# Max-score pass widened to the full 34-row operands, with zeroed maximum rows loaded for each batch and the constant rows loaded earlier

A Trainium2 kernel in raw Bass, reviewed for correctness before it was run.

## The reference

~~~python
import numpy as np
import jax
import jax.numpy as jnp
def _softmax(x, axis=-1):
    return jax.nn.softmax(x, axis=axis)
def _gelu(x):
    return jax.nn.gelu(x, approximate=True)
def _silu(x):
    return jax.nn.silu(x)
def _sigmoid(x):
    return jax.nn.sigmoid(x)
def _layernorm(x, axis=-1, eps=1e-05):
    m = jnp.mean(x, axis=axis, keepdims=True)
    v = jnp.var(x, axis=axis, keepdims=True)
    return (x - m) / jnp.sqrt(v + eps)
def _scatter_add(tgt, idx, src, axis=0):
    return tgt.at[idx].add(src)
def _segment_sum(src, seg, n):
    return jax.ops.segment_sum(src, seg, n)
kernel_name = 'mk_prb_d1_jaxref_r8_e23d6b'
def setup_inputs(seed: int=0):
    np.random.seed(seed)
    _w = jnp.asarray
    def _L0_attn_setup():
        import jax, jax.numpy as jnp
        import numpy as np
        HIDDEN = 128
        HEADS = 16
        HEAD = HIDDEN // HEADS
        def _ternary_weight(key, shape):
            g = jax.random.normal(key, shape, dtype=jnp.float32)
            return jnp.where(jnp.abs(g) < 0.6, 0.0, jnp.sign(g)).astype(jnp.float32)
        def _tlin(x, w, s, b):
            return jnp.einsum('bsh,oh->bso', x, w) * s + b
        key = jax.random.key(seed)
        ks = jax.random.split(key, 10)
        x = jax.random.normal(ks[0], (2, 256, HIDDEN), dtype=jnp.float32)
        d = {'x': x}
        names = ['q', 'k', 'v', 'o']
        for i, n in enumerate(names):
            d[f'w_{n}'] = _ternary_weight(ks[1 + i], (HIDDEN, HIDDEN))
            d[f's_{n}'] = jnp.float32(0.02)
            d[f'b_{n}'] = jax.random.normal(ks[5 + i], (HIDDEN,), dtype=jnp.float32) * 0.02
        return d
    _L0_attn_in = _L0_attn_setup()
    def _L0_ffn_setup():
        import jax, jax.numpy as jnp
        import numpy as np
        import math
        D_IN = 128
        FEATURES = (512, 512, 128)
        BATCH, SEQ = (8, 256)
        def _conn_dense(kernel_bool, x):
            w = jnp.where(kernel_bool, jnp.float32(1.0), jnp.float32(-1.0))
            return x @ w
        key = jax.random.key(seed)
        kx, kk0, kk1, kk2 = jax.random.split(key, 4)
        x = jax.random.normal(kx, (BATCH, SEQ, D_IN), dtype=jnp.float32)
        k0 = jax.random.randint(kk0, (2 * D_IN, FEATURES[0]), 0, 2).astype(jnp.bool_)
        k1 = jax.random.randint(kk1, (FEATURES[0], FEATURES[1]), 0, 2).astype(jnp.bool_)
        k2 = jax.random.randint(kk2, (FEATURES[1], FEATURES[2]), 0, 2).astype(jnp.bool_)
        s0 = jnp.asarray(1.0 / math.sqrt(2 * D_IN), dtype=jnp.float32)
        s1 = jnp.asarray(1.0 / math.sqrt(FEATURES[0]), dtype=jnp.float32)
        s2 = jnp.asarray(1.0 / math.sqrt(FEATURES[1]), dtype=jnp.float32)
        return {'x': x, 'k0': k0, 'k1': k1, 'k2': k2, 's0': s0, 's1': s1, 's2': s2}
    _L0_ffn_in = _L0_ffn_setup()
    _d = {'L0_attn_x': _L0_attn_in['x'], 'L0_attn_w_q': _L0_attn_in['w_q'], 'L0_attn_s_q': _L0_attn_in['s_q'], 'L0_attn_b_q': _L0_attn_in['b_q'], 'L0_attn_w_k': _L0_attn_in['w_k'], 'L0_attn_s_k': _L0_attn_in['s_k'], 'L0_attn_b_k': _L0_attn_in['b_k'], 'L0_attn_w_v': _L0_attn_in['w_v'], 'L0_attn_s_v': _L0_attn_in['s_v'], 'L0_attn_b_v': _L0_attn_in['b_v'], 'L0_attn_w_o': _L0_attn_in['w_o'], 'L0_attn_s_o': _L0_attn_in['s_o'], 'L0_attn_b_o': _L0_attn_in['b_o'], 'L0_ffn_k0': _L0_ffn_in['k0'], 'L0_ffn_k1': _L0_ffn_in['k1'], 'L0_ffn_k2': _L0_ffn_in['k2'], 'L0_ffn_s0': _L0_ffn_in['s0'], 'L0_ffn_s1': _L0_ffn_in['s1'], 'L0_ffn_s2': _L0_ffn_in['s2']}
    _x0 = _d['L0_attn_x']
    _d['L0_attn_x'] = jax.random.normal(jax.random.fold_in(jax.random.key(seed), 1), (16, 256, 128), dtype=_x0.dtype)
    del _x0
    return _d
def reference(L0_attn_x, L0_attn_w_q, L0_attn_s_q, L0_attn_b_q, L0_attn_w_k, L0_attn_s_k, L0_attn_b_k, L0_attn_w_v, L0_attn_s_v, L0_attn_b_v, L0_attn_w_o, L0_attn_s_o, L0_attn_b_o, L0_ffn_k0, L0_ffn_k1, L0_ffn_k2, L0_ffn_s0, L0_ffn_s1, L0_ffn_s2):
    def _L0_attn_ref(x, w_q, s_q, b_q, w_k, s_k, b_k, w_v, s_v, b_v, w_o, s_o, b_o):
        import jax, jax.numpy as jnp
        import numpy as np
        HIDDEN = 128
        HEADS = 16
        HEAD = HIDDEN // HEADS
        def _ternary_weight(key, shape):
            g = jax.random.normal(key, shape, dtype=jnp.float32)
            return jnp.where(jnp.abs(g) < 0.6, 0.0, jnp.sign(g)).astype(jnp.float32)
        def _tlin(x, w, s, b):
            return jnp.einsum('bsh,oh->bso', x, w) * s + b
        B, S, H = x.shape
        def split_heads(t):
            return t.reshape(B, S, HEADS, HEAD).transpose(0, 2, 1, 3)
        q = split_heads(_tlin(x, w_q, s_q, b_q))
        k = split_heads(_tlin(x, w_k, s_k, b_k))
        v = split_heads(_tlin(x, w_v, s_v, b_v))
        scores = jnp.einsum('bhqd,bhkd->bhqk', q, k) / jnp.sqrt(jnp.float32(HEAD))
        attn = jax.nn.softmax(scores, axis=-1)
        ctx = jnp.einsum('bhqk,bhkd->bhqd', attn, v)
        ctx = ctx.transpose(0, 2, 1, 3).reshape(B, S, H)
        return _tlin(ctx, w_o, s_o, b_o)
    def _L0_ffn_ref(x, k0, k1, k2, s0, s1, s2):
        import jax, jax.numpy as jnp
        import numpy as np
        import math
        D_IN = 128
        FEATURES = (512, 512, 128)
        BATCH, SEQ = (8, 256)
        def _conn_dense(kernel_bool, x):
            w = jnp.where(kernel_bool, jnp.float32(1.0), jnp.float32(-1.0))
            return x @ w
        h = jnp.concatenate([x, -x], axis=-1)
        h = s0 * _conn_dense(k0, h)
        h = jax.nn.relu(h) * 2
        h = s1 * _conn_dense(k1, h)
        h = jax.nn.relu(h) * 2
        h = s2 * _conn_dense(k2, h)
        return h
    x = L0_attn_x
    xn = _layernorm(x, axis=-1)
    x = x + _L0_attn_ref(xn, L0_attn_w_q, L0_attn_s_q, L0_attn_b_q, L0_attn_w_k, L0_attn_s_k, L0_attn_b_k, L0_attn_w_v, L0_attn_s_v, L0_attn_b_v, L0_attn_w_o, L0_attn_s_o, L0_attn_b_o) + _L0_ffn_ref(xn, L0_ffn_k0, L0_ffn_k1, L0_ffn_k2, L0_ffn_s0, L0_ffn_s1, L0_ffn_s2)
    return x
_drawn_inputs = setup_inputs
def setup_inputs(seed=0):
    import zlib
    import numpy as np
    out = dict(_drawn_inputs(seed))
    spreads = {}
    factors = {'L0_attn_w_q': 8.0,
     'L0_attn_b_q': 8.0,
     'L0_attn_w_k': 8.0,
     'L0_attn_b_k': 8.0,
     'L0_attn_w_v': 8.0,
     'L0_attn_b_v': 8.0,
     'L0_attn_w_o': 8.0,
     'L0_attn_b_o': 5.915}
    for name, (base, spread) in spreads.items():
        noise = np.random.default_rng([zlib.crc32(name.encode()), seed]).standard_normal(out[name].shape)
        drawn = base * np.exp(spread * noise) if base else spread * noise
        out[name] = jnp.asarray(drawn.astype(out[name].dtype))
    for name, factor in factors.items():
        out[name] = (out[name] * factor).astype(out[name].dtype)
    return out
~~~

## The kernel before

This version passed the check below.

Parts that the change does not touch are left out, as marked.

~~~python
import itertools
from contextlib import ExitStack
import concourse.bass as bass
from concourse import mybir
BATCH, SEQ, HID = 16, 256, 128
HEADS, DH = 16, 8
HALF = HEADS // 2
FEAT = 512
P = 128
TT = SEQ // P
FB = FEAT // P
PARTS = 2
ROWS = DH * PARTS * PARTS
MROWS = ROWS + PARTS
TILE = P // 2
COLS = HALF * SEQ
QUARTER = HALF // 2
HROWS = PARTS * QUARTER * TT
GROUP = 4
GROUPS = HEADS // GROUP
VC = 32
EPS = 1e-5
EXP_SCALE = float(DH) ** -0.5
X_UP = 2.0 ** 12
W0_DOWN = 2.0 ** -4
W1_DOWN = 2.0 ** -9
XN_MOST = 11.32
LEAST = 1e-15
K_UP = 2.0 ** 14
SCORE_UP = 2.0 ** 28
MAX_UP = 2.0 ** 14
FFN_SCALE = 2.0 * 2.0 * 2.0 / (X_UP * W0_DOWN * W1_DOWN)
LAST_STEP = BATCH + 2
WARM_START, WARM_FIRST_STEP = 16, 30
L2_LAG = 1
TURN = 32
BANK = {"qk": 0, "l0b": 0, "l1a": 0, "l0a": 1, "l1b": 1, "max1": 2, "l2": 2, "max0": 2, "o": 2}
class Step:
    def __init__(self, first):
        self.first = first
    def has(self, lag):
        return 0 <= self.first - lag < BATCH
    def batch(self, lag):
        return self.first - lag
    def par(self, lag):
        return self.batch(lag) % 2
    def third(self, lag):
        return self.batch(lag) % 3
    def wait(self, eng, sem, per_batch, lag, k):
# ... lines 50 to 59 left out
def build(nc, x, w4, bqkv, bo, sc7, k0, k1, k2, out):
    f32, bf16, f16, u8 = mybir.dt.float32, mybir.dt.bfloat16, mybir.dt.float16, mybir.dt.uint8
    ALU, ACT, AX = mybir.AluOpType, mybir.ActivationFunctionType, mybir.AxisListType
    q_scratch = nc.dram_tensor("q_scratch", (2 * DH, PARTS, HALF, SEQ), f16, kind="Internal").ap()
    k_scratch = nc.dram_tensor("k_scratch", (2 * DH, PARTS, HALF, SEQ), f16, kind="Internal").ap()
    with ExitStack() as ctx:
        def sb(name, shape, dt):
            return ctx.enter_context(nc.sbuf_tensor(name, shape, dt))
        def sem(name):
            return ctx.enter_context(nc.semaphore(name))
# ... lines 70 to 75 left out
        k2_sb = sb("k2_sb", [P, FB, HID], u8)
        w0d = sb("w0d", [P, FEAT], f16)
        w0 = sb("w0", [P, FEAT], f16)
        w1 = sb("w1", [P, FB, FEAT], f16)
        w2 = sb("w2", [P, FB, HID], f16)
        sc_down = sb("sc_down", [P, 3], f32)
        sgn = sb("sgn", [P, 8], f32)
        ffn_scale = sb("ffn_scale", [P, 1], f32)
        ident = sb("ident", [P, P], f32)
        ident16 = sb("ident16", [P, P], f16)
        ones_f32 = sb("ones_f32", [P, P], f32)
        w_abs = sb("w_abs", [P, 2, HID], f32)
# ... lines 88 to 101 left out
        minus_half = sb("minus_half", [P, TT], f32)
        rstd = sb("rstd", [P, TT], f32)
        xn = sb("xn", [P, TT, HID], f32)
        xres = [sb(f"xres{n}", [P, TT, HID], f32) for n in range(2)]
        xT = [sb(f"xT{n}", [P, SEQ], f32) for n in range(2)]
        xT_hi = [sb(f"xT_hi{n}", [P, SEQ], f16) for n in range(2)]
        xT_lo = [sb(f"xT_lo{n}", [P, SEQ], f16) for n in range(2)]
        qk = sb("qk", [P, 2, SEQ], f32)
        qk_part = sb("qk_part", [P, PARTS, 2, SEQ], f16)
        q_rows = [sb(f"q_rows{n}", [P, COLS], f16) for n in range(3)]
        k_rows = [sb(f"k_rows{n}", [P, COLS], f16) for n in range(3)]
        neg_max = sb("neg_max", [P, 2, 2, QUARTER, TT], f32)
        max_down = sb("max_down", [P, 2, QUARTER * TT], f32)
        max_part = sb("max_part", [P, 2, 2, PARTS, QUARTER, TT], f16)
        max_rows = [sb(f"max_rows{n}", [2 * HROWS, P], f16) for n in range(2)]
        v_ext = [sb(f"v_ext{n}", [P, TT, HEADS, VC], f32) for n in range(2)]
        r0_hi = sb("r0_hi", [P, FB, SEQ], f16)
        r0_lo = sb("r0_lo", [P, FB, SEQ], f16)
        r1_hi = sb("r1_hi", [P, FB, SEQ], f16)
        r1_lo = sb("r1_lo", [P, FB, SEQ], f16)
        ffn = [sb(f"ffn{n}", [P, TT, HID], f32) for n in range(2)]
        y = [sb(f"y{n}", [P, TT, HID], f32) for n in range(2)]
        ones = sb("ones", [PARTS, SEQ], f16)
        probs = [sb(f"probs{n}", [P, GROUP, TT, SEQ], f32) for n in range(2)]
        turned = sb("turned", [P, GROUPS, SEQ // TURN, VC], f32)
        rden = sb("rden", [P, GROUPS, SEQ // TURN], f32)
        ctxn = sb("ctxn", [P, SEQ // TURN, GROUPS, DH], f32)
        ctx_back = sb("ctx_back", [P, SEQ], f32)
        ctxT = sb("ctxT", [P, SEQ], f32)
        outs = [sb(f"outs{n}", [P, TT, HID], f32) for n in range(2)]
        def bank(name, count=1):
            return ctx.enter_context(nc.psum_tensor(name, [P, count * 2 * SEQ], f32))
        s_pair = bank("s_pair", 2)
        st_pair = bank("st_pair", 2)
        ctx_bank = bank("ctx_bank")
        work = [bank(f"work{n}") for n in range(3)]
        def max_pairs(s):
            return [s_pair] if s.has(2) else [s_pair, st_pair]
        def exp_pairs(s):
            return [st_pair] if s.has(1) else [st_pair, s_pair]
        def psum(name):
            return work[BANK[name]]
        attn_weights_loaded = sem("attn_weights_loaded")
        bo_loaded = sem("bo_loaded")
        ffn_weights_loaded = sem("ffn_weights_loaded")
        x_loaded = [sem(f"x_loaded{n}") for n in range(2)]
        hi_stored = sem("hi_stored")
        lo_stored = sem("lo_stored")
        rows_loaded = sem("rows_loaded")
        max_rows_loaded = [sem(f"max_rows_loaded{n}") for n in range(2)]
        out_stored = [sem(f"out_stored{n}") for n in range(2)]
        ident_zeroed = sem("ident_zeroed")
        ident_ready = sem("ident_ready")
        ones_ready = sem("ones_ready")
        ones_loaded = sem("ones_loaded")
        v_zeroed = sem("v_zeroed")
        v_ones_ready = sem("v_ones_ready")
# ... lines 159 to 189 left out
        v_psum = sem("v_psum")
        v_ready = sem("v_ready")
        l0_psum = sem("l0_psum")
        r0_hi_ready = sem("r0_hi_ready")
        r0_ready = sem("r0_ready")
        l1_psum = sem("l1_psum")
        r1_hi_ready = sem("r1_hi_ready")
        r1_ready = sem("r1_ready")
        l2_psum = sem("l2_psum")
        ffn_ready = sem("ffn_ready")
        y_ready = sem("y_ready")
        st_psum = sem("st_psum")
        probs_ready = sem("probs_ready")
        ctx_psum = sem("ctx_psum")
        ctx_turned = sem("ctx_turned")
        rden_ready = sem("rden_ready")
        ctxn_ready = sem("ctxn_ready")
        ctx_back_ready = sem("ctx_back_ready")
        ctxT_ready = sem("ctxT_ready")
        o_psum = sem("o_psum")
        out_ready = sem("out_ready")
        N_ATTN_DMAS = 3
        N_FFN_DMAS = 3
        LOADS = 16 * 6
        MAX_LOADS = 16 * 2
        block = ctx.enter_context(nc.Block())
        def split_xT(s, engine, eng):
            s.wait(eng, xT_copied, 2, 0, 2)
            s.wait(eng, l0_psum, 2, 2, 2)
            engine.tensor_tensor(xT_lo[s.par(0)][:, :], xT[s.par(0)][:, :], xT_hi[s.par(0)][:, :],
                                 ALU.subtract).then_inc(xT_split, 1)
        def split_qk(s, engine, eng):
            s.wait(eng, hi_ready, 1, 0, 1)
            s.wait(eng, lo_stored, 16 * 2, 1, 16 * 2)
            engine.tensor_tensor(qk_part[:, 1, :, :], qk[:, :, :], qk_part[:, 0, :, :], ALU.subtract
                                 ).then_inc(lo_ready, 1)
        @block.sync
        def _(sp):
            def step(s):
                if s.has(-1):
                    s.wait(sp, xn_ready, 1, 1, 1)
                    s.wait(sp, xres_ready, 1, 1, 1)
                    sp.dma_start(xin[s.par(-1)][:, :, :],
                                 x[s.batch(-1):s.batch(-1) + 1, :, :].rearrange("a (t p) c -> p (a t) c", p=P)
                                 ).then_inc(x_loaded[s.par(-1)], 16)
                if s.first == -1:
                    load_weights()
                if s.has(0):
                    s.wait(sp, rows_loaded, LOADS, 1, LOADS)
                    store_part(s, 0, hi_ready, hi_stored)
                if s.has(2):
                    s.wait(sp, max_rows_ready, 2, 2, 2)
                    store_max(s, 2, 1)
                if s.has(0):
                    store_part(s, 1, lo_ready, lo_stored)
                    s.wait(sp, st_psum, HALF, 3, HALF)
                    load_k_rows(s, 0, hi_stored)
                    load_k_rows(s, 1, lo_stored)
                    for par in range(2):
                        q_src = q_scratch[par * DH:(par + 1) * DH].rearrange("d (a x) e t -> (d a) x (e t)", x=1)
                        sp.dma_start(q_rows[s.third(0)][par * TILE:par * TILE + ROWS, :],
                                     q_src.to_broadcast([DH * PARTS, PARTS, COLS])).then_inc(rows_loaded, 16)
                if s.has(1):
                    s.wait(sp, max_rows_ready, 2, 1, 1)
                    store_max(s, 1, 0)
                if s.has(3):
                    s.wait(sp, out_ready, 1, 3, 1)
                    sp.dma_start(out[s.batch(3):s.batch(3) + 1, :, :].rearrange("a (t p) c -> p (a t) c", p=P),
                                 outs[s.par(3)][:, :, :]).then_inc(out_stored[s.par(3)], 16)
                if s.first == 0:
                    sp.wait_ge(ones_ready, 2)
                    for n in range(3):
                        for par in range(2):
                            sp.dma_start(k_rows[n][par * TILE + ROWS:par * TILE + MROWS, :],
                                         ones[:, :].rearrange("r (x t) -> r x t", x=1
                                                              ).to_broadcast([PARTS, HALF, SEQ])
                                         ).then_inc(ones_loaded, 16)
            def store_part(s, part, ready, stored):
                s.wait(sp, ready, 1, 0, 1)
                sp.dma_start(k_scratch[:, part], qk_part[:, part, 1, :]).then_inc(stored, 16)
                sp.dma_start(q_scratch[:, part], qk_part[:, part, 0, :]).then_inc(stored, 16)
            def load_k_rows(s, b, stored):
                s.wait(sp, stored, 32, 0, 32)
                for par in range(2):
                    first = par * TILE + b
                    k_src = k_scratch[par * DH:(par + 1) * DH, b:b + 1].rearrange("d x e t -> d x (e t)")
                    sp.dma_start(k_rows[s.third(0)][first:first + ROWS - b:PARTS, :],
                                 k_src.to_broadcast([DH, PARTS, COLS])).then_inc(rows_loaded, 16)
            def store_max(s, lag, half):
                for par in range(2):
                    sp.dma_start(q_rows[s.third(lag)][par * TILE + ROWS:par * TILE + MROWS,
                                                    half * COLS // 2:(half + 1) * COLS // 2],
                                 max_rows[half][par * HROWS:(par + 1) * HROWS, :]).then_inc(max_rows_loaded[half], 16)
            def load_weights():
                u32 = mybir.dt.uint32
                for dst, src, loaded in (
                        (w_sb[:, :, :], w4, attn_weights_loaded),
                        (sc_sb[:, :], sc7.to_broadcast([P, 7]), attn_weights_loaded),
                        (bqkv_sb[:, :], bqkv, attn_weights_loaded),
                        (k0_sb[:, :, :].bitcast(u32), k0.rearrange("(a p) f -> p a f", p=P), ffn_weights_loaded),
                        (k1_sb[:, :, :].bitcast(u32), k1.rearrange("(a p) f -> p a f", p=P), ffn_weights_loaded),
                        (k2_sb[:, :, :].bitcast(u32), k2.rearrange("(a p) f -> p a f", p=P), ffn_weights_loaded),
                        (bo_sb[:, 0, :], bo.to_broadcast([P, HID]), bo_loaded)):
                    sp.dma_start(dst, src).then_inc(loaded, 16)
            run_steps(sp, step)
            for n in range(2):
                sp.wait_ge(out_stored[n], 16 * BATCH // 2)
        @block.gpsimd
        def _(pool):
            def step(s):
                if s.has(2):
                    split_max(s, 2, 1)
                if s.has(0) and s.first != 0:
                    split_xT(s, nc.gpsimd, pool)
                if s.has(2):
                    s.wait(pool, ffn_ready, 1, 2, 1)
                    s.wait(pool, xres_ready, 1, 2, 1)
                    s.wait(pool, out_ready, 1, 4, 1)
                    nc.gpsimd.tensor_tensor(y[s.par(2)][:, :, :], ffn[s.par(2)][:, :, :], xres[s.par(2)][:, :, :],
                                            ALU.add).then_inc(y_ready, 1)
                if s.has(0):
                    residual(s)
                    if s.first != 0:
                        split_qk(s, nc.gpsimd, pool)
                if s.has(3):
                    s.wait(pool, rden_ready, 1, 3, 1)
                    s.wait(pool, ctx_turned, 2, 3, 2)
                    s.wait(pool, ctx_back_ready, 1, 4, 1)
                    nc.gpsimd.tensor_tensor(
                        ctxn[:, :, :, :].rearrange("p b g d -> p g b d"), turned[:, :, :, 0:DH],
                        rden[:, :, :].unsqueeze(3).to_broadcast([P, GROUPS, SEQ // TURN, DH]), ALU.mult
                        ).then_inc(ctxn_ready, 1)
                if s.has(1):
                    split_max(s, 1, 0)
                if s.first == 0:
                    for n in range(2):
                        nc.gpsimd.memset(v_ext[n][:, :, :, :], 0.0).then_inc(v_zeroed, 1)
                    pool.wait_ge(v_zeroed, 2)
                    for n in range(2):
                        nc.gpsimd.memset(v_ext[n][:, :, :, DH:DH + 1], 1.0).then_inc(v_ones_ready, 1)
                if s.has(-1):
                    s.wait(pool, meanvar_ready, TT, -1, TT)
                    nc.gpsimd.tensor_tensor(var_eps[:, :], meanvar[:, :, 1], eps[:, :], ALU.add
                                            ).then_inc(ln_pool_step, 1)
                    if s.first >= 0:
                        s.wait(pool, xT_psum, 1, 0, 1)
                        nc.gpsimd.tensor_tensor(xn[:, :, :], xin[s.par(-1)][:, :, :],
                                                meanvar[:, :, 0:1].to_broadcast([P, TT, HID]), ALU.subtract
                                                ).then_inc(xn_centred, 1)
                    s.wait(pool, ln_pool_step, 2, -1, 1)
                    nc.gpsimd.tensor_tensor(rstd[:, :], var_eps[:, :], minus_half[:, :], ALU.pow
                                            ).then_inc(ln_pool_step, 1)
                    if s.first >= 0:
                        s.wait(pool, ln_pool_step, 2, -1, 2)
                        s.wait(pool, xn_centred, 1, 0, 1)
                        nc.gpsimd.tensor_tensor(xn[:, :, :], xn[:, :, :],
                                                rstd[:, :].unsqueeze(2).to_broadcast([P, TT, HID]), ALU.mult
                                                ).then_inc(xn_ready, 1)
            def split_max(s, lag, half):
                full, part = neg_max[:, half], max_part[:, half]
                s.wait(pool, max_ready, HALF, lag, QUARTER * (half + 1))
                s.wait(pool, maxT_psum, 2, lag + 1, half + 1)
                nc.gpsimd.tensor_scalar(max_down[:, :, :], full.rearrange("p x h t -> p x (h t)"), 1.0 / MAX_UP, None,
                                        ALU.mult).then_inc(max_hi_ready, 1)
                nc.gpsimd.tensor_scalar(part[:, :, 0].rearrange("p x h t -> p x (h t)"),
                                        full.rearrange("p x h t -> p x (h t)"), 1.0 / MAX_UP, None, ALU.mult
                                        ).then_inc(max_hi_ready, 1)
                s.wait(pool, max_hi_ready, 4, lag, 2 * half + 2)
                nc.gpsimd.tensor_tensor(part[:, :, 1].rearrange("p x h t -> p x (h t)"), max_down[:, :, :],
                                        part[:, :, 0].rearrange("p x h t -> p x (h t)"), ALU.subtract
                                        ).then_inc(max_parts_ready, 1)
            def residual(s):
                if s.first == 0:
                    pool.wait_ge(bo_loaded, 16)
                s.wait_dma(pool, x_loaded, 0)
                s.wait(pool, y_ready, 1, 2, 1)
                nc.gpsimd.tensor_tensor(xres[s.par(0)][:, :, :], xin[s.par(0)][:, :, :],
                                        bo_sb[:, :, :].to_broadcast([P, TT, HID]), ALU.add
                                        ).then_inc(xres_ready, 1)
            nc.gpsimd.memset(minus_half[:, :], -0.5).then_inc(half_ready, 1)
            nc.gpsimd.memset(eps[:, :], EPS).then_inc(half_ready, 1)
            pool.wait_ge(half_ready, 2)
            nc.gpsimd.memset(ident[:, :], 0.0).then_inc(ident_zeroed, 1)
            nc.gpsimd.memset(ident16[:, :], 0.0).then_inc(ident_zeroed, 1)
            pool.wait_ge(ident_zeroed, 2)
            for m in (ident, ident16):
                nc.gpsimd.affine_select(out=m[:, :], in_=m[:, :], compare_op=ALU.not_equal, fill=1.0, base=0,
                                        pattern=[[-1, P]], channel_multiplier=1).then_inc(ident_ready, 1)
            nc.gpsimd.memset(ones[:, :], MAX_UP).then_inc(ones_ready, 1)
            nc.gpsimd.memset(ones_f32[:, :], 1.0).then_inc(ones_ready, 1)
            run_steps(pool, step)
        @block.scalar
        def _(act):
            def relu_hi(k, b, dst, ready):
                nc.scalar.activation(dst[:, 2 * k:2 * k + 2, :].rearrange("p m t -> p (m t)"), b[:, :],
                                     ACT.Relu).then_inc(ready, 1)
            def step(s):
                for j in range(HALF):
                    if s.has(2):
                        s.wait(act, st_psum, HALF, 2, j + 1)
                        if j % 2 == 0:
                            s.wait(act, ctx_psum, GROUPS, 2, j // 2 - 1)
                        pairs = exp_pairs(s)
                        nc.scalar.activation(
                            probs[j // 2 % 2][:, j % 2 * 2:j % 2 * 2 + 2, :, :].rearrange("p h k q -> p (h k q)"),
                            pairs[j % len(pairs)][:, :], ACT.Exp, scale=exp_scale[:, :]).then_inc(probs_ready, 1)
                    if j == 0 and s.has(0):
                        if s.first == 0:
                            act.wait_ge(rows_scale_ready, 3)
                        s.wait(act, qk_psum, 1, 0, 1)
                        s.wait(act, lo_ready, 1, 1, 1)
                        for n in range(2):
                            nc.scalar.activation(qk[:, n, :], work[0][:, n * SEQ:(n + 1) * SEQ], ACT.Identity,
# ... lines 403 to 411 left out
                    if j == 3 and s.has(1):
                        if s.first == 1:
                            act.wait_ge(w12_ready, 3)
                        s.wait(act, l2_psum, 1, 1, 1)
# ... lines 416 to 435 left out
                    if j == 7 and s.has(1):
                        s.wait(act, v_psum, 1, 1, 1)
                        s.wait(act, ctx_psum, GROUPS, 3, GROUPS)
                        if s.first == 1:
                            act.wait_ge(v_ones_ready, 2)
                        nc.scalar.activation(
# ... lines 442 to 450 left out
            def copy_max(s, lag, half):
                s.wait(act, maxT_psum, 2, lag, half + 1)
                s.wait(act, max_rows_loaded[half], MAX_LOADS, lag + 1, MAX_LOADS)
                src = psum(f"max{half}")[:, :].bitcast(f16)
                nc.scalar.activation(max_rows[half][:, :], src[0:2 * HROWS, 0:P], ACT.Copy
                                     ).then_inc(max_rows_ready, 1)
# ... lines 457 to 462 left out
        def _(dve):
# ... lines 464 to 472 left out
            def step(s):
                if s.first == -1:
                    token_stats(s)
                    dve.wait_ge(ln_step, TT)
# ... lines 477 to 484 left out
                    return
                if s.first == 0:
                    scale_signs()
                    row_scales()
                for j in range(HALF):
                    if s.has(1):
                        s.wait(dve, s_psum, HALF, 1, j + 1)
                        s.wait(dve, max_parts_ready, 2, 2, j // QUARTER + 1)
                        pairs = max_pairs(s)
                        nc.vector.tensor_reduce(out=neg_max[:, j // QUARTER, :, j % QUARTER, :],
                                                in_=pairs[j % len(pairs)][:, :].rearrange("p (x q k) -> p x q k", x=2, q=TT),
                                                op=ALU.max, axis=AX.X, negate=True).then_inc(max_ready, 1)
                    if j == 0 and s.first == 0:
                        split_xT(s, nc.vector, dve)
                    if j == 0 and s.has(1):
                        s.wait(dve, r1_hi_ready, 2, 1, 2)
                        relu_lo(1, psum("l1b"), r1_hi, r1_lo, r1_ready)
                    if j == 0 and s.has(0):
# ... lines 503 to 505 left out
                        nc.vector.tensor_copy(qk_part[:, 0, :, :], qk[:, :, :]).then_inc(hi_ready, 1)
                    if j == 0 and s.first == 0:
                        split_qk(s, nc.vector, dve)
                        first_layer_weights()
# ... lines 510 to 515 left out
                    if j == 2 and s.has(0):
                        s.wait(dve, l1_psum, 2, 1, 2)
                        for k, name in enumerate(("l0a", "l0b")):
                            s.wait(dve, r0_hi_ready, 2, 0, k + 1)
                            relu_lo(k, psum(name), r0_hi, r0_lo, r0_ready)
                    if j == 2 and s.first == 0:
                        second_layer_weights(1)
                    if j == 3 and s.has(3):
                        s.wait(dve, ctxn_ready, 1, 3, 1)
                        s.wait(dve, ctxT_ready, 1, 4, 1)
                        nc.vector.transpose(ctx_back[:, :], ctxn[:, :, :, :].rearrange("p b g d -> p (b g d)")
                                            ).then_inc(ctx_back_ready, 1)
                    if j == 4 and s.first == 0:
                        third_layer_weights()
                    if j == 3 and s.has(-1):
# ... lines 531 to 630 left out
        def _(pe):
            mm = nc.tensor.matmul
            USERS = [("qk", 0, qk_scaled, 2, 2), ("l0b", 0, r0_ready, 2, 2), ("l1a", 0, r1_ready, 2, 1),
# ... lines 634 to 636 left out
            def take_bank(s, name):
                users = [u for u in USERS if BANK[u[0]] == BANK[name]]
                at = [u[0] for u in users].index(name)
                for back in range(1, len(users) + 1):
                    _, lag, done, per_batch, k = users[(at - back) % len(users)]
                    lag += 1 if back > at else 0
                    if s.has(lag):
                        s.wait(pe, done, per_batch, lag, k)
                        break
                return psum(name)
            def rows_of(rows, n, head, lines):
                base, c = head % 2 * TILE, head // 2 * SEQ
                return rows[n][base:base + lines, c:c + SEQ]
            def scores_for_exp(s, j):
                if j % QUARTER == 0:
                    s.wait(pe, max_rows_loaded[j // QUARTER], MAX_LOADS, 2, MAX_LOADS)
                pairs = exp_pairs(s)
                s.wait(pe, probs_ready, HALF, 2, j if j == 0 else j + 1 - len(pairs))
                if s.first == 2 and j == 0:
                    s.wait(pe, max_ready, HALF, 2, HALF)
                if not s.has(1) and j == 1:
                    s.wait(pe, max_ready, HALF, 2, HALF)
                dst = pairs[j % len(pairs)]
                for kt in range(TT):
                    for par in range(2):
                        q, k = (rows_of(rows, s.third(2), 2 * j + par, MROWS) for rows in (q_rows, k_rows))
                        c = (TT * par + kt) * SEQ
                        last = mm(dst[:, c:c + SEQ], k[:, kt * P:(kt + 1) * P], q, start=True, stop=True)
                last.then_inc(st_psum, 1)
            def scores_for_max(s, j):
                if j == 0:
                    s.wait(pe, rows_loaded, LOADS, 1, LOADS)
                pairs = max_pairs(s)
                s.wait(pe, max_ready, HALF, 1, j + 1 - len(pairs))
                dst = pairs[j % len(pairs)]
                for qt in range(TT):
                    for par in range(2):
                        q, k = (rows_of(rows, s.third(1), 2 * j + par, ROWS) for rows in (q_rows, k_rows))
                        c = (TT * par + qt) * SEQ
                        last = mm(dst[:, c:c + SEQ], q[:, qt * P:(qt + 1) * P], k, start=True, stop=True)
                last.then_inc(s_psum, 1)
            def context(s, lag, g):
                s.wait(pe, probs_ready, HALF, lag, 2 * (g + 1))
                s.wait(pe, ctx_turned, 2, lag, g // 2)
                if g == 0:
                    s.wait(pe, v_ready, 1, lag, 1)
                for kt in range(TT):
                    for j in range(GROUP):
                        last = mm(ctx_bank[VC * j:VC * (j + 1), g % 2 * SEQ:(g % 2 + 1) * SEQ], v_ext[s.par(lag)][:, kt, GROUP * g + j, :],
                                  probs[g % 2][:, j, kt, :], start=kt == 0, stop=kt == TT - 1)
                last.then_inc(ctx_psum, 1)
            def max_to_rows(s, lag, half):
                s.wait(pe, max_parts_ready, 2, lag, half + 1)
                b = take_bank(s, f"max{half}")[:, :].bitcast(f16)
                nc.tensor.transpose(b[0:2 * HROWS, 0:P],
                                    max_part[:, half].rearrange("p x r h t -> p (x r h t)"), ident16[:, :]
                                    ).then_inc(maxT_psum, 1)
            def layer0(s, k, b):
                for m in range(2):
                    c = (2 * k + m) * P
                    for n, part in enumerate((xT_hi, xT_lo)):
                        last = mm(b[:, m * SEQ:(m + 1) * SEQ], w0[:, c:c + P], part[s.par(0)][:, :],
                                  start=n == 0, stop=n == 1)
                last.then_inc(l0_psum, 1)
            def layer1_block(b, m):
                for kk in range(FB):
                    for n, part in enumerate((r0_hi, r0_lo)):
                        last = mm(b[:, (m % 2) * SEQ:(m % 2 + 1) * SEQ], w1[:, kk, m * P:(m + 1) * P],
                                  part[:, kk, :], start=kk == n == 0, stop=kk == FB - 1 and n == 1)
                return last
            def layer2_tile(b, t):
                for kk in range(FB):
                    for n, part in enumerate((r1_hi, r1_lo)):
                        last = mm(b[:, t * HID:(t + 1) * HID], part[:, kk, t * P:(t + 1) * P], w2[:, kk, :],
                                  start=kk == n == 0, stop=kk == FB - 1 and n == 1)
                return last
            def keep_warm(n):
                for _ in range(n):
                    nc.tensor.transpose(st_pair[:, 0:P], ident[:, :], ident[:, :])
            def step(s):
                for j in range(HALF):
                    if s.first == 0 and j == 4:
                        keep_warm(WARM_FIRST_STEP)
                    if s.first == 2 and j == 0:
                        pe.wait_ge(ones_loaded, 96)
                    if s.has(2):
                        scores_for_exp(s, j)
                    if s.has(1):
                        scores_for_max(s, j)
                    if j == 0 and s.has(0):
                        s.wait(pe, xT_copied, 2, 0, 2)
                        for n in range(2):
                            last = mm(work[0][:, n * SEQ:(n + 1) * SEQ], w_sb[:, n, :], xT[s.par(0)][:, :],
                                      start=True, stop=True)
                        last.then_inc(qk_psum, 1)
                    if j == 0 and s.has(2):
                        max_to_rows(s, 2, 1)
                    if j == 1 and s.has(3):
                        context(s, 3, 3)
                    if j == 1 and s.has(0):
                        if s.first == 0:
                            pe.wait_ge(w0_ready, 1)
                        s.wait(pe, xT_split, 1, 0, 1)
                        layer0(s, 0, take_bank(s, "l0a"))
                        layer0(s, 1, take_bank(s, "l0b"))
                    if j == 2 and s.has(2):
                        context(s, 2, 0)
                    if j == 2 and s.has(1):
                        if s.first == 1:
                            pe.wait_ge(w12_ready, 3)
                        s.wait(pe, r1_ready, 2, 1, 2)
                        layer2_tile(take_bank(s, "l2"), 0)
                    if j == 3 and s.has(1):
                        layer2_tile(psum("l2"), 1).then_inc(l2_psum, 1)
                    if j == 3 and s.has(0):
                        if s.first == 0:
                            pe.wait_ge(w12_ready, 2)
                        s.wait(pe, r0_ready, 2, 0, 2)
                        layer1_block(take_bank(s, "l1a"), 0)
                    if j == 4 and s.has(2):
# ... lines 757 to 763 left out
                    if j == 5 and s.has(3):
                        s.wait(pe, ctxT_ready, 1, 3, 1)
                        b = take_bank(s, "o")
                        for q in range(TT):
# ... lines 768 to 774 left out
                    if j == 7 and (s.has(1) or s.has(-1)):
                        s.wait(pe, v_ready, 1, 2, 1)
                        if s.has(0):
                            s.wait(pe, r1_ready, 2, 0, 1)
                    if j == 7 and s.has(1):
                        for kt in range(TT):
                            last = mm(work[0][:, kt * HID:(kt + 1) * HID], xT[s.par(1)][:, kt * P:(kt + 1) * P],
                                      w_sb[:, 2, :], start=True, stop=True)
                        last.then_inc(v_psum, 1)
                    if j == 7 and s.has(-1):
                        s.wait(pe, xn_ready, 1, -1, 1)
                        for tt in range(TT):
                            c = (TT + tt) * P
                            last = nc.tensor.transpose(work[0][:, c:c + P], xn[:, tt, :], ident[:, :])
                        last.then_inc(xT_psum, 1)
                    if j == 7 and s.first == -1:
                        pe.wait_ge(most_ready, 1)
                        mm(psum("l2")[:, 2:3], ones_f32[:, :], most_qk[:, :], start=True, stop=True
                           ).then_inc(most_psum, 1)
            pe.wait_ge(ident_ready, 2)
            keep_warm(WARM_START)
            pe.wait_ge(attn_weights_loaded, 16 * N_ATTN_DMAS)
            pe.wait_ge(w_abs_ready, 1)
            pe.wait_ge(ones_ready, 2)
            for n in range(2):
                last = mm(psum("l2")[:, n:n + 1], w_abs[:, n, :], ones_f32[:, 0:1], start=True, stop=True)
            last.then_inc(w_sum_psum, 1)
            run_steps(pe, step)
def kernel(L0_attn_x, L0_attn_w_q, L0_attn_s_q, L0_attn_b_q, L0_attn_w_k, L0_attn_s_k, L0_attn_b_k,
           L0_attn_w_v, L0_attn_s_v, L0_attn_b_v, L0_attn_w_o, L0_attn_s_o, L0_attn_b_o,
           L0_ffn_k0, L0_ffn_k1, L0_ffn_k2, L0_ffn_s0, L0_ffn_s1, L0_ffn_s2):
    import numpy as np
    import concourse.bacc as bacc
    from concourse.bass_utils import run_bass_kernel_spmd
    def by_parity_dim_head(a):
        a = np.asarray(a)
        return np.moveaxis(a.reshape(a.shape[:-1] + (HALF, 2, DH)), -3, -1).reshape(a.shape)
    def by_tile_group(a):
        a = np.asarray(a)
        return np.swapaxes(a.reshape((GROUPS, GROUP, DH) + a.shape[1:]), 0, 1).reshape(a.shape)
    w4 = np.stack([by_parity_dim_head(np.asarray(L0_attn_w_q).T), by_parity_dim_head(np.asarray(L0_attn_w_k).T),
                   np.asarray(L0_attn_w_v).T, by_tile_group(np.asarray(L0_attn_w_o).T)], axis=1)
    arrays = {
        "x": np.asarray(L0_attn_x),
        "w4": w4,
        "bqkv": np.stack([by_parity_dim_head(L0_attn_b_q), by_parity_dim_head(L0_attn_b_k), by_tile_group(L0_attn_b_v)],
                         axis=1),
# ... lines 822 to 830 left out
    args = [nc.dram_tensor(n, a.shape, mybir.dt.from_np(a.dtype), kind="ExternalInput").ap()
            for n, a in arrays.items()]
    out = nc.dram_tensor("out", (BATCH, SEQ, HID), mybir.dt.float32, kind="ExternalOutput").ap()
# ... lines 834 to 837 left out
~~~

## The change

The max pass and the exp pass should use operands of the same height, so `scores_for_max` now takes `MROWS` rows instead of `ROWS`. For the two extra rows to contribute nothing, a `zeros` tile is broadcast by DMA into the maximum rows of `q_rows` for every batch before that batch's max pass. The real maxima then overwrite those rows ahead of the exp pass. The constant rows of `k_rows` move to the first step so that they are in place one step sooner, and `LOADS` grows to count the two new transfers.

~~~diff
--- before.py
+++ after.py
@@ -121,8 +121,9 @@
         r1_lo = sb("r1_lo", [P, FB, SEQ], f16)
         ffn = [sb(f"ffn{n}", [P, TT, HID], f32) for n in range(2)]
         y = [sb(f"y{n}", [P, TT, HID], f32) for n in range(2)]
         ones = sb("ones", [PARTS, SEQ], f16)
+        zeros = sb("zeros", [PARTS, SEQ], f16)
         probs = [sb(f"probs{n}", [P, GROUP, TT, SEQ], f32) for n in range(2)]
         turned = sb("turned", [P, GROUPS, SEQ // TURN, VC], f32)
         rden = sb("rden", [P, GROUPS, SEQ // TURN], f32)
         ctxn = sb("ctxn", [P, SEQ // TURN, GROUPS, DH], f32)
@@ -209,9 +210,9 @@
         o_psum = sem("o_psum")
         out_ready = sem("out_ready")
         N_ATTN_DMAS = 3
         N_FFN_DMAS = 3
-        LOADS = 16 * 6
+        LOADS = 16 * 8
         MAX_LOADS = 16 * 2
         block = ctx.enter_context(nc.Block())
         def split_xT(s, engine, eng):
             s.wait(eng, xT_copied, 2, 0, 2)
@@ -233,17 +234,31 @@
                                  x[s.batch(-1):s.batch(-1) + 1, :, :].rearrange("a (t p) c -> p (a t) c", p=P)
                                  ).then_inc(x_loaded[s.par(-1)], 16)
                 if s.first == -1:
                     load_weights()
+                if s.first == -1:
+                    sp.wait_ge(ones_ready, 3)
+                    for n in range(3):
+                        for par in range(2):
+                            sp.dma_start(k_rows[n][par * TILE + ROWS:par * TILE + MROWS, :],
+                                         ones[:, :].rearrange("r (x t) -> r x t", x=1
+                                                              ).to_broadcast([PARTS, HALF, SEQ])
+                                         ).then_inc(ones_loaded, 16)
                 if s.has(0):
+                    if s.first == 0:
+                        sp.wait_ge(ones_ready, 3)
+                    s.wait(sp, st_psum, HALF, 3, HALF)
+                    for par in range(2):
+                        sp.dma_start(q_rows[s.third(0)][par * TILE + ROWS:par * TILE + MROWS, :],
+                                     zeros[:, :].rearrange("r (x t) -> r x t", x=1).to_broadcast([PARTS, HALF, SEQ])
+                                     ).then_inc(rows_loaded, 16)
                     s.wait(sp, rows_loaded, LOADS, 1, LOADS)
                     store_part(s, 0, hi_ready, hi_stored)
                 if s.has(2):
                     s.wait(sp, max_rows_ready, 2, 2, 2)
                     store_max(s, 2, 1)
                 if s.has(0):
                     store_part(s, 1, lo_ready, lo_stored)
-                    s.wait(sp, st_psum, HALF, 3, HALF)
                     load_k_rows(s, 0, hi_stored)
                     load_k_rows(s, 1, lo_stored)
                     for par in range(2):
                         q_src = q_scratch[par * DH:(par + 1) * DH].rearrange("d (a x) e t -> (d a) x (e t)", x=1)
@@ -255,16 +270,8 @@
                 if s.has(3):
                     s.wait(sp, out_ready, 1, 3, 1)
                     sp.dma_start(out[s.batch(3):s.batch(3) + 1, :, :].rearrange("a (t p) c -> p (a t) c", p=P),
                                  outs[s.par(3)][:, :, :]).then_inc(out_stored[s.par(3)], 16)
-                if s.first == 0:
-                    sp.wait_ge(ones_ready, 2)
-                    for n in range(3):
-                        for par in range(2):
-                            sp.dma_start(k_rows[n][par * TILE + ROWS:par * TILE + MROWS, :],
-                                         ones[:, :].rearrange("r (x t) -> r x t", x=1
-                                                              ).to_broadcast([PARTS, HALF, SEQ])
-                                         ).then_inc(ones_loaded, 16)
             def store_part(s, part, ready, stored):
                 s.wait(sp, ready, 1, 0, 1)
                 sp.dma_start(k_scratch[:, part], qk_part[:, part, 1, :]).then_inc(stored, 16)
                 sp.dma_start(q_scratch[:, part], qk_part[:, part, 0, :]).then_inc(stored, 16)
@@ -375,8 +382,9 @@
             for m in (ident, ident16):
                 nc.gpsimd.affine_select(out=m[:, :], in_=m[:, :], compare_op=ALU.not_equal, fill=1.0, base=0,
                                         pattern=[[-1, P]], channel_multiplier=1).then_inc(ident_ready, 1)
             nc.gpsimd.memset(ones[:, :], MAX_UP).then_inc(ones_ready, 1)
+            nc.gpsimd.memset(zeros[:, :], 0.0).then_inc(ones_ready, 1)
             nc.gpsimd.memset(ones_f32[:, :], 1.0).then_inc(ones_ready, 1)
             run_steps(pool, step)
         @block.scalar
         def _(act):
@@ -670,9 +678,9 @@
                 s.wait(pe, max_ready, HALF, 1, j + 1 - len(pairs))
                 dst = pairs[j % len(pairs)]
                 for qt in range(TT):
                     for par in range(2):
-                        q, k = (rows_of(rows, s.third(1), 2 * j + par, ROWS) for rows in (q_rows, k_rows))
+                        q, k = (rows_of(rows, s.third(1), 2 * j + par, MROWS) for rows in (q_rows, k_rows))
                         c = (TT * par + qt) * SEQ
                         last = mm(dst[:, c:c + SEQ], q[:, qt * P:(qt + 1) * P], k, start=True, stop=True)
                 last.then_inc(s_psum, 1)
             def context(s, lag, g):
@@ -716,9 +724,9 @@
             def step(s):
                 for j in range(HALF):
                     if s.first == 0 and j == 4:
                         keep_warm(WARM_FIRST_STEP)
-                    if s.first == 2 and j == 0:
+                    if s.first == 1 and j == 0:
                         pe.wait_ge(ones_loaded, 96)
                     if s.has(2):
                         scores_for_exp(s, j)
                     if s.has(1):
@@ -794,9 +802,9 @@
             pe.wait_ge(ident_ready, 2)
             keep_warm(WARM_START)
             pe.wait_ge(attn_weights_loaded, 16 * N_ATTN_DMAS)
             pe.wait_ge(w_abs_ready, 1)
-            pe.wait_ge(ones_ready, 2)
+            pe.wait_ge(ones_ready, 3)
             for n in range(2):
                 last = mm(psum("l2")[:, n:n + 1], w_abs[:, n, :], ones_f32[:, 0:1], start=True, stop=True)
             last.then_inc(w_sum_psum, 1)
             run_steps(pe, step)
~~~

## The check

The check is the build for the chip, then a run in the instruction-level simulator with its race detector on. The run must end, and the outputs must be finite and agree with the reference within bounds. The ways it can end:

A. it passes
B. a data race: two accesses to the same memory (SBUF, PSUM or DRAM) that nothing orders, a PSUM bank conflict among them
C. a semaphore race: a wait that different increments can meet, or an increment or clear that is not ordered with a wait and can change what the wait sees
D. deadlock or hang: instructions wait on each other for ever, whether the build finds the cycle, the simulator stops, or the run times out
E. NaN or inf turns up in an output or on the way
F. wrong values: finite, but they differ from the reference by more than the check allows
G. a read of memory that was never written or still holds another tile's data, or an access out of bounds
H. the build refuses the kernel: no space, an operand or instruction that the hardware rules do not allow, or a check of the builder such as low-precision accumulation
I. the chip stops the program with an error

## The review, before the run

**Counts.** Each batch now increments `rows_loaded` by two zero DMAs, four from the two `load_k_rows` calls and two for q. That is 8 × 16 = 128, which equals `LOADS = 16 * 8`. `ones_ready` gets three Pool increments, and the visible waits ask for 3. `ones_loaded` gets 6 × 16 = 96, and PE now waits for it at step 1, the first max pass.

**Zero rows against the previous user of the slot.** `q_rows[s.third(0)]` last served batch s-3. `s.wait(sp, st_psum, HALF, 3, HALF)` now precedes the zero DMA. PE reached that count only after waiting on both `max_rows_loaded` halves, so the old max stores and exp reads are finished. Safe.

**Zero rows against store_max.** Half 0 of the maxima lands while the max pass may still be reading j = 5..7. The store follows `max_rows_ready`, the transpose, `split_max` and `max_ready` of the first four j, hence their `s_psum`. It writes columns 0..COLS/2 only, while the remaining reads use the other half. Half 1 follows all eight. Safe.

**k_rows constants.** The rows at offsets 32 and 33 have no other writer, since `load_k_rows` stays within offsets 0..31. Safe.

**Deadlock.** The `st_psum` wait moved ahead of the `hi_ready` wait. `hi_ready` of batch s already needs PE's step s, which comes after the exp pass of batch s-3 in step s-1. No cycle is added. The step -1 wait on `ones_ready` depends only on Pool's preamble.

**Shapes, space, numerics.** The zero DMA has the same pattern as the existing ones DMA. The new tile takes 512 bytes per partition. A K of 34 at base 0 or 64 is already used by the exp pass. 0 × `MAX_UP` adds exactly zero.

**rows_loaded in flight: the least trusted place.** Before the change, SP waited for all of batch s-1's loads before it issued anything for batch s on this semaphore. Now the order in step s is: zero DMAs with `.then_inc(rows_loaded, 16)`, then `s.wait(sp, rows_loaded, LOADS, 1, LOADS)`. The zeros of batch s are issued before batch s-1's loads are known to be complete.

Take step 1. In step 0 SP issued two zero loads, four k loads and two q loads, for a full count of 128. In step 1 it waits for `xn_ready` and `xres_ready` of batch 0, both already met, and sends an x load. The `st_psum` wait names batch -2 and has no effect. The two zero DMAs of batch 1 then go out, so up to 160 increments are outstanding.

SP's wait is for 128. Six of batch 0's eight loads plus both zero DMAs of batch 1 also make 128, with the q loads still in flight. PE's `s.wait(pe, rows_loaded, LOADS, 1, LOADS)` in `scores_for_max` has the same flaw.

In steady state the intervening `st_psum`, `max_rows_ready` and `out_ready` waits concern batches s-3, s-2 and s-4. None implies that batch s-1's rows have landed.

Sharing the issuing queue does not help. The Trainium skill's "DMA: Bandwidth & Descriptors" page says completion is not FIFO per issuing engine, and that two in-flight DMAs on one semaphore can satisfy a wait early. The code otherwise avoids this with `x_loaded`, `out_stored` and `max_rows_loaded` split in two.

The consequences would be PE reading rows not yet loaded, and `store_part` overwriting scratch still being read. The ambiguous wait itself should be reported first. The zero DMAs need their own semaphore, or must be issued after the wait, with PE's wait covered as well.

Chances: A 6%, B 6%, C 84%, D 1%, E 0.5%, F 0.5%, G 1%, H 0.5%, I 0.5%.

Forecast: C

## The result

The version failed with a semaphore race.

~~~text
SemaphoreRace: SP (I-91) waits for semaphore $107 rows_loaded >= 128, which can be met by SP (I-69) (incremented it to 16), SP (I-70) (incremented it to 32), SP (I-78) (incremented it to 48), SP (I-79) (incremented it to 64), SP (I-81) (incremented it to 80), SP (I-82) (incremented it to 96), SP (I-83) (incremented it to 112), SP (I-84) (incremented it to 128) and also by SP (I-78) (incremented it to 48), SP (I-79) (incremented it to 64), SP (I-81) (incremented it to 80), SP (I-82) (incremented it to 96), SP (I-83) (incremented it to 112), SP (I-84) (incremented it to 128), SP (I-88) (incremented it to 144), SP (I-89) (incremented it to 160): on hardware the wait may pass after either.
~~~

## The repair

A later version passed the same check. Against the failing version:

~~~diff
--- before.py
+++ after.py
@@ -241,23 +241,23 @@
                         for par in range(2):
                             sp.dma_start(k_rows[n][par * TILE + ROWS:par * TILE + MROWS, :],
                                          ones[:, :].rearrange("r (x t) -> r x t", x=1
                                                               ).to_broadcast([PARTS, HALF, SEQ])
                                          ).then_inc(ones_loaded, 16)
                 if s.has(0):
                     if s.first == 0:
                         sp.wait_ge(ones_ready, 3)
                     s.wait(sp, st_psum, HALF, 3, HALF)
+                    s.wait(sp, rows_loaded, LOADS, 1, LOADS)
                     for par in range(2):
                         sp.dma_start(q_rows[s.third(0)][par * TILE + ROWS:par * TILE + MROWS, :],
                                      zeros[:, :].rearrange("r (x t) -> r x t", x=1).to_broadcast([PARTS, HALF, SEQ])
                                      ).then_inc(rows_loaded, 16)
-                    s.wait(sp, rows_loaded, LOADS, 1, LOADS)
                     store_part(s, 0, hi_ready, hi_stored)
                 if s.has(2):
                     s.wait(sp, max_rows_ready, 2, 2, 2)
                     store_max(s, 2, 1)
                 if s.has(0):
                     store_part(s, 1, lo_ready, lo_stored)
                     load_k_rows(s, 0, hi_stored)
                     load_k_rows(s, 1, lo_stored)
                     for par in range(2):
~~~

## Which parts matter

Each of these was run through the same check:

- only the part of the repair at lines 250 to 250 (from `for par in range(2):`) of the failing version: passed the check
- only the part of the repair at lines 254 to 254 (from `s.wait(sp, rows_loaded, LOADS, 1, LOADS)`) of the failing version: failed with a semaphore race ("SemaphoreRace: PE (I-3111) waits for semaphore $107 rows_loaded >= 128, which can be met by SP (I-69) (incremented it to 16), SP (I-70) (incremented it to 32), SP (I-78) (incremented it to 48), SP (I-79) (incremented it to 64), SP (I-81) (incremented it to 80), SP (I-82) (incremented it to 96), SP (I-83) (incremented it to 112), SP (I-84) (incremented it to 128) and also by SP (I-78) (incremented it to 48), SP (I-79) (incremented it to 64), SP (I-81) (incremented it to 80), SP (I-82) (incremented it to 96), SP (I-83) (incremented it to 112), SP (I-84) (i")

## Why

**The fault.** The change adds two transfers per batch to `rows_loaded` and issues them ahead of the wait that closed the previous batch. In the failing version the order in SP's step is: the zero loop with `.then_inc(rows_loaded, 16)`, then `s.wait(sp, rows_loaded, LOADS, 1, LOADS)`. Increments of batch s are therefore in flight while batch s-1 is still being counted on the same semaphore.

**The arithmetic.** Each batch makes eight increments of 16, so `LOADS` is 128 and the total is right. The message lists them in issue order.

- I-69 and I-70 bring the count to 16 and 32. They are the zero DMAs of step 0, the first step where `s.has(0)` holds.
- I-78, I-79, I-81 and I-82 are the four DMAs of the two `load_k_rows` calls. I-83 and I-84 are the two q loads, which bring the count to 128.
- I-88 and I-89 bring it to 144 and 160. As ninth and tenth increments they are the zero DMAs of step 1.

I-91 waits for 128. The eight DMAs of batch 0 meet it. So do the last six of batch 0 plus I-88 and I-89, without I-69 and I-70. Both sets are 8 × 16.

The tool does not take the increments of I-69 and I-70 as landed before those of I-88 and I-89 merely because SP issued them in that order, and no wait on `rows_loaded` stands between them. The `st_psum` wait in between does not help. `s.wait(sp, st_psum, HALF, 3, HALF)` at step 1 names batch -2. In later steps it names batch s-3, which says nothing about the loads of batch s-1. The same overlap thus recurs in later steps by reading, although the message shows only the first.

In the version before, the `rows_loaded` wait stood ahead of every DMA that incremented the semaphore for the new batch, so only one batch was ever in flight on it.

**The repair.** It does two things: it inserts the wait before the zero loop and deletes the wait after it. The runs of the parts separate them.

- The insertion alone passed. This is the cure. With `s.wait(sp, rows_loaded, LOADS, 1, LOADS)` before the loop, I-88 and I-89 cannot start until batch 0 has reached 128, so only batch 0's eight increments can make 128. The old wait left below it is then already met and harmless.
- The deletion alone failed, now at PE I-3111 with the same threshold. That is the wait at the top of `scores_for_max`. As far as its cut-off message goes, it names the same sets of increments; by the code, nothing then holds back the step 1 zeros.

PE's line is unchanged in the repair. Ordering SP's issue is enough to make PE's wait unambiguous too. This is a cure and not a silencing: the wait now proves that all of batch s-1's loads have landed before any increment for batch s is issued. It also still stands before `store_part`, which overwrites the scratch those loads read.

Deleting the second wait is only tidying. The wider max operands, the earlier constant rows and the `ones_ready` counts of 3 are unchanged in the repaired version and have nothing to do with the failure.

**Not settled.** The tool prints one alternative set, so it does not show whether other sets, such as one missing the q loads, would have been reported. It stopped at the first finding, so it does not show whether a data race would also have been found.

## On a chip

It can do harm on a chip. The Trainium skill's "DMA: Bandwidth & Descriptors" page states that completion is not FIFO per issuing engine, and that a wait on a semaphore shared by two DMAs in flight can pass before the earlier one has landed. By the code, PE could then read q or k rows not yet loaded, or `store_part` could overwrite scratch still being read; how often is not shown, and nothing was run on a chip.

## The review in hindsight

The review was right. The step that decided it was to compare issue order with the wait: "The zeros of batch s are issued before batch s-1's loads are known to be complete." It then counted 160 outstanding against a threshold of 128, and it saw that `scores_for_max` has the same wait, which the deletion-only run confirms.

Its example set leaves out the q loads; the tool's leaves out batch 0's zeros. The mechanism and the arithmetic are the same.

One suggestion was weak: "The zero DMAs need their own semaphore". A single new semaphore with the zeros still issued first could leave the increments of batch 0's and batch 1's zeros exchangeable to the tool, and the tool's own set, with I-88 and I-89 in place of I-69 and I-70, shows that exchange (not run). The review's other option, that the zeros "must be issued after the wait", is the repair that passed, and it covered PE's wait as the review asked.

## What to carry to other kernels

When a DMA is added to a group counted by one semaphore, checking that the per-batch total matches the threshold is not enough. Check also that the wait for the previous batch's full count stands before the first increment of the next batch, wherever the new DMA is placed. If it does not, list every set of outstanding increments that reaches the threshold, for every engine that waits on the semaphore, remembering that on a chip one DMA's 16 can arrive in parts. Issuing from one engine in program order does not order the completions.
